# A change to a kernel

A Trainium2 kernel in raw Bass. Each change is traced through the code before it is run; then its result is given, and at the end why.

## The inputs

The reference program's inputs, by name, type and shape:

~~~text
L0_attn_a_x: float32 [8, 1024, 256]
L0_attn_a_Wqkv: float32 [256, 768]
L0_attn_a_bqkv: float32 [768]
L0_attn_a_Wout: float32 [256, 256]
L0_attn_a_bout: float32 [256]
L0_attn_a_Wgate: float32 [256, 256]
L0_attn_a_bgate: float32 [256]
L0_attn_a_pos_bias: float32 [40, 16]
L0_attn_b_W1: float32 [256, 768]
L0_attn_b_b1: float32 [768]
L0_attn_b_W2: float32 [256, 256]
L0_attn_b_b2: float32 [256]
L0_ffn_gate_w: float32 [32, 256]
L0_ffn_gate_b: float32 [32]
L0_ffn_w1: float32 [32, 257, 1024]
L0_ffn_w2: float32 [32, 1025, 256]
~~~

## The kernel

This version passes the check below. Parts that the changes do not touch are left out, as marked.

~~~python
from contextlib import ExitStack
import concourse.bass as bass
from concourse import mybir
P = 128
F32 = mybir.dt.float32
BF16 = mybir.dt.bfloat16
ALU = mybir.AluOpType
ACT = mybir.ActivationFunctionType
AX = mybir.AxisListType
B, N, D = 8, 1024, 256
NT = N // P
KD = D // P
H, HD = 16, 16
G, HG = 4, 4
PARTS = 3
PART_PAIRS = ((0, 0), (1, 1), (2, 0), (0, 1), (1, 0), (0, 2))
QK_ROWS = len(PART_PAIRS) * HD
ALL_ROWS = QK_ROWS + PARTS
NE, HE, TOPK = 32, 1024, 8
# ... lines 20 to 24 left out
def runs(which):
    out = []
    for r, pair in enumerate(PART_PAIRS):
        if out and pair[which] == out[-1][1] + out[-1][2]:
            out[-1][2] += 1
        else:
            out.append([r, pair[which], 1])
    return out
# ... lines 33 to 35 left out
    first, second = count(1), count(2)
# ... lines 37 to 58 left out
BLK = 32
# ... lines 60 to 67 left out
AT_ROWS = 32
# ... lines 69 to 105 left out
    first = [("z", 0, 0), ("zt", 0, 0), ("z", 0, 1), ("zt", 0, 1)] + projection("q", 0, 0) + projection("k", 0, 0)
# ... lines 107 to 142 left out
        elif waiting and (step[0] in ("S", "mx", "v", "zt", "ot") or step[0] == "PV" and step[4] in (3, 7)):
# ... lines 144 to 151 left out
def band_attention(nc, x, x_sb, stats, ident, w, scratch):
    BY_TOKEN, BY_RESIDUE = 4, 3
# ... lines 154 to 168 left out
    def count(name, *step):
        return nth[name, step]
    def before(b, g, back=1):
        n = b * G + g - back
        return divmod(n, G) if n >= 0 else None
    with ExitStack() as ctx:
        sb = lambda name, shape, dt=F32: ctx.enter_context(nc.sbuf_tensor("a_" + name, shape, dt))
        sem = lambda name: ctx.enter_context(nc.semaphore("a_" + name))
# ... lines 177 to 184 left out
        neg_rows = row_home[AT_ROWS:AT_ROWS + HG * PARTS, :, :]
        ident16 = sb("ident16", [P, P], BF16)
# ... lines 187 to 199 left out
        parts = sb("parts", [P, PARTS, N], BF16)
# ... lines 201 to 205 left out
        VW = HG * (HD + 1)
# ... lines 207 to 209 left out
        tops = sb("tops", [P, HG, 2, NT])
# ... lines 211 to 213 left out
        neg_max = sb("neg_max", [P, HG, NT])
        neg_parts = sb("neg_parts", [P, HG, PARTS, NT], BF16)
# ... lines 216 to 226 left out
        with ExitStack() as setup:
            ssb = lambda name, shape, dt=F32: setup.enter_context(nc.sbuf_tensor("a_" + name, shape, dt))
# ... lines 229 to 232 left out
            row = ssb("row", [1, 3, D])
# ... lines 234 to 239 left out
            with nc.Block() as block:
# ... lines 241 to 299 left out
                def _(dve):
# ... lines 301 to 309 left out
                    for n, off in enumerate(NEAR):
                        at = 2 * BLK - 1 - off
# ... lines 312 to 349 left out
        filled, taken_dve, taken_act = (sem(n) for n in ("filled", "taken_dve", "taken_act"))
        probs_ready, pv_done, ote_done, z_ready, mred_chain, gmul_done, recip_done, spread_steps = (
# ... lines 352 to 355 left out
        mrows_in = [sem(f"mrows_in{pair}") for pair in range(2)]
        stacked = [sem(f"stacked{n}") for n in range(BY_TOKEN)]
        STACK, VIN = 16 * sum(len(runs(which)) for which in range(2)), 16 * 6
# ... lines 359 to 366 left out
        with nc.Block() as block:
            @block.gpsimd
            def _(pool):
                for step in seq:
# ... lines 371 to 395 left out
                    elif kind == "turn":
                        _, b, g, pair = step
# ... lines 398 to 405 left out
            def _(sp):
                for step in seq:
                    kind = step[0]
                    if kind == "stack":
                        _, b, g, pair = step
# ... lines 411 to 415 left out
                        head = g % 2 * HG + 2 * pair
                        for m, stack in enumerate((q_near, k_near)):
                            for row, part, parts_n in runs(m):
                                src = scratch["parts_near"].ap()[b % 2, m, g // 2, head:head + 2, part:part + parts_n]
# ... lines 420 to 434 left out
                    elif kind == "vin":
# ... lines 436 to 439 left out
                        src = scratch["values"].ap()[b % 2, :, g * VW:(g + 1) * VW]
# ... lines 441 to 447 left out
            def _(pe):
# ... lines 449 to 459 left out
                def products(dst, rows, h, left, right, ahead, start):
                    for blk in range(N // BLK):
                        i, c = divmod(blk, 4)
                        lo = BLK * blk - (0 if ahead else BLK)
                        first, last = max(lo, 0), min(lo + 64, N)
                        at = 64 * i - lo
                        pe.matmul(dst[BLK * c:BLK * (c + 1), at + first:at + last], left[0][rows, h, BLK * blk:BLK * (blk + 1)],
                                  right[0][rows, h, first:last], start=start, stop=True, skip_group_check=True)
                    for r in range(LINKS):
                        pair, r2 = divmod(r, 2)
                        at = 512 + 64 * pair
# ... lines 471 to 489 left out
                for step in seq:
# ... lines 491 to 498 left out
                    elif kind == "mx":
# ... lines 500 to 507 left out
                        for kind in range(2):
                            pe.matmul(dst[:, 512 * kind:512 * (kind + 1)], ident16[:, :],
                                      bias_q[kind][:, HG * g + h, :].unsqueeze(1).to_broadcast([P, NT, 64]), start=True, stop=False,
                                      skip_group_check=True)
# ... lines 512 to 529 left out
                    elif kind == "PV":
# ... lines 531 to 536 left out
                        if k == 0:
                            for blk in range(4 * c, 4 * c + 4):
                                lo, end = BLK * blk, min(N, BLK * blk + 64)
                                while lo < end:
                                    top = min(end, (lo // 512 + 1) * 512)
                                    for h in range(HG):
                                        at = 64 * c + lo - BLK * blk
                                        ins = pe.matmul(outT_ps[BLK * h:BLK * h + HD + 1, lo:top],
                                                        v_near[:, c, blk % 4, (HD + 1) * h:(HD + 1) * (h + 1)],
                                                        probs[h][:, at:at + top - lo], start=lo in (0, 512) and blk in (0, 15), stop=False,
                                                        skip_group_check=True)
                                    lo = top
                        else:
                            for r in (2 * c, 2 * c + 1):
                                for half in range(2):
                                    for h in range(HG):
                                        at = 512 + 64 * c + 32 * half
                                        ins = pe.matmul(outT_ps[BLK * h:BLK * h + HD + 1, 512 * half + r:512 * (half + 1):LINKS],
                                                        v_far[:, r, (HD + 1) * h:(HD + 1) * (h + 1)],
                                                        probs[h][:, at:at + 32], start=False, stop=c == NT - 1,
                                                        skip_group_check=True)
# ... lines 558 to 596 left out
            def _(dve):
                for step in seq:
# ... lines 599 to 652 left out
                    elif kind in BY_DVE:
                        src = slot_of(step)
# ... lines 655 to 703 left out
            def _(act):
                def store(part, b, half, which):
                    act.wait_ge((part0_done, part1_done, part2_done)[part], count(f"part{part}", f"part{part}", b, half, which))
                    if b >= 2:
                        for g, pair in ((2 * half, 0), (2 * half, 1), (2 * half + 1, 0), (2 * half + 1, 1)):
                            n = ring(b - 2, g, pair, BY_TOKEN)
                            act.wait_ge(stacked[n], STACK * count(f"stack{n}", "stack", b - 2, g, pair))
                    act.dma_start(scratch["parts_near"].ap()[b % 2, "qk".index(which), half, :, part], parts[:, part, :]).then_inc(spilled[part], 16)
                for step in seq:
# ... lines 713 to 716 left out
                    elif kind == "S":
                        _, b, g, h = step
                        act.wait_ge(taken_dve, nth["taken_dve", step])
                        act.activation(probs[h][:, :], probs[h][:, :], ACT.Exp).then_inc(probs_ready, 1)
                    elif kind == "mt":
                        _, b, g = step
                        act.wait_ge(filled, count("filled", "mt", b, g))
                        if prev := before(b, g):
                            for rows in mrows_in:
                                act.wait_ge(rows, MROW * count("mrow", "mrow", *prev))
                        act.activation(neg_rows[:, 0, :], slot_of(step)[AT_ROWS:AT_ROWS + HG * PARTS, :], ACT.Copy).then_inc(rows_kept, 1)
                    elif kind == "ote":
                        _, b, g = step
                        act.wait_ge(pv_done, count("PV", "PV", b, g, 1, NT - 1))
                        if prev := before(b, g):
                            act.wait_ge(filled, count("filled", "ot", *prev))
                        act.activation(outT[:, :], outT_ps[:, :], ACT.Copy).then_inc(ote_done, 1)
                    elif kind == "part0":
                        _, b, half, which = step
                        act.wait_ge(taken_dve, count("taken_dve", which, b, half))
                        hold(act, spilled[0], 16 * (count("part0", *step) - 1))
                        act.activation(parts[:, 0, :], full, ACT.Copy).then_inc(part0_done, 1)
                        store(0, *step[1:])
                    elif kind == "part1":
# ... lines 741 to 743 left out
                        act.activation(parts[:, 1, :], full, ACT.Copy).then_inc(part1_done, 1)
# ... lines 745 to 747 left out
                    elif kind == "turn":
                        _, b, g, pair = step
# ... lines 750 to 752 left out
                        act.wait_ge(stacked[near], STACK * count(f"stack{near}", "stack", b, g, pair))
                        for h in range(2):
                            act.activation(k_far[far][0:QK_ROWS, h, :].rearrange("p (r a) -> p r a", r=LINKS),
                                           k_near[near][0:QK_ROWS, h, :].rearrange("p (a r) -> p r a", r=LINKS), ACT.Copy).then_inc(turned_k, 1)
                    elif kind in BY_ACT:
                        _, b, i4 = step
                        src = slot_of(step)[:, :]
# ... lines 760 to 776 left out
                        ins.then_inc(taken_act, 1)
UNITS = 5
BEATS = 4 * HG + HG // 2
SLOTS_PS = 3
DEPTH = 3
def unit_tiles(u):
    return ((u - 1, 0), (7 - u, N - P * u)) if u < 4 else ((3, 0),)
def unit_maxima(u):
    return ((NT - u, 0), (u, N - P * u)) if u < 4 else ((4, 0),)
def dense_schedule():
    def projections(b, half):
        out = []
        for which in "qk":
# ... lines 790 to 805 left out
    def pieces(b, g, u):
# ... lines 807 to 809 left out
        for n, (j, at) in enumerate(unit_tiles(u)):
            for lo, hi in ((P * (j + 1), 512), (max(512, P * (j + 1)), N)):
                if lo < hi:
                    out.append(("PV", b, g, u, n, lo, hi))
        return out
    def outputs(b):
        return [("ot", b, 3), ("at", b, 0), ("op", b, 0), ("at", b, 1), ("op", b, 1)]
    def others(b, g):
        out = [[] for _ in range(BEATS)]
        def put(steps, first, every=1):
            for n, step in enumerate(steps):
                out[first + n * every].append(step)
# ... lines 822 to 834 left out
    seq = tokens(0) + projections(0, 0) + [("stack", 0, 0)] + projections(0, 1) + [("stack", 0, 1)] + values(0)
# ... lines 836 to 838 left out
    for b in range(B):
        for g in range(G):
            ahead, after = divmod(b * G + g + 2, G), divmod(b * G + g + 1, G)
            beside = others(b, g)
            tops = maxima(*after) if after[0] < B else [[]] * BEATS
            if ahead[0] < B:
                seq.append(("stack",) + ahead)
            for n, step in enumerate(beat_units("S", b, g)):
                u, h = step[3:]
                seq.append(step)
                if h == 0:
                    left += pieces(b, g, u - 1) if u else []
                for _ in range((h > 0) if u < 4 else 1 + h):
                    if left:
                        seq.append(left.pop(0))
                        if seq[-1][3] == UNITS - 1:
                            seq.append(("ote",) + seq[-1][1:3])
                seq += tops[n] + beside[n]
# ... lines 857 to 862 stand in the diff
            "bias_rows": sb("bias_rows", [PARTS, 2, D], BF16), "ones_rows": sb("ones_rows", [PARTS, P], BF16),
            "ident16": sb("ident16", [P, P], BF16), "later": sb("later", [P, P], BF16)}
def dense_attention(nc, x_sb, stats, ident, w, scratch):
    seq = dense_schedule()
    BY_DVE = ("mx", "q", "k", "ot", "op", "mt")
    BY_ACT = ("S", "zt", "v", "at")
    nth, total = {}, {}
    for name, kinds in {"filled": BY_DVE + BY_ACT, "taken_dve": BY_DVE, "taken_act": BY_ACT, "qk": ("q", "k"), **{kind: (kind,) for kind in (
            "S", "PV", "ote", "z", "mred", "part0", "rest1", "part1", "part2", "mrow")}}.items():
# ... lines 872 to 874 left out
    for step in seq:
        name = f"spill_{step[3]}" if step[0] == "spill" else f"stack{(step[1] * G + step[2]) % DEPTH}" if step[0] == "stack" else None
# ... lines 877 to 879 left out
    def count(name, *step):
        return nth[name, step]
    def before(b, g, back=1):
        n = b * G + g - back
        return divmod(n, G) if n >= 0 else None
    def last_unit(b, g):
        return "S", b, g, UNITS - 1, HG // 2 - 1
# ... lines 887 to 890 left out
    with ExitStack() as ctx:
        sb = lambda name, shape, dt=F32: ctx.enter_context(nc.sbuf_tensor("b_" + name, shape, dt))
        sem = lambda name: ctx.enter_context(nc.semaphore("b_" + name))
# ... lines 894 to 896 left out
        V_BIAS, OUT_BIAS = range(2)
        wqk, wv, wout, bqk, bias_rows, ones_rows, ident16, later = (
            w[name] for name in ("wqk", "wv", "wout", "bqk", "bias_rows", "ones_rows", "ident16", "later"))
        stat_steps, std_ready = sem("stat_steps"), sem("std_ready")
        zb = sb("zb", [P, 4, D])
# ... lines 902 to 915 stand in the diff
        flat = sb("flat", [P, NT, D])
# ... lines 917 to 931 stand in the diff
        def probs_of(b, g, u, h):
            return probs[HG * (((b * G + g) * UNITS + u) % 2) + h]
        def stack_of(b, g):
            return (b * G + g) % DEPTH
        with nc.Block() as block:
            @block.sync
            def _(sp):
                for step in seq:
                    kind = step[0]
                    if kind == "spill":
# ... lines 942 to 944 left out
                        if b:
                            for g in (2 * half, 2 * half + 1):
                                n = stack_of(b - 1, g)
                                sp.wait_ge(stacked[n], STACK * count(f"stack{n}", "stack", b - 1, g))
                        for part in range(PARTS):
                            sp.dma_start(scratch["parts"].ap()[m, half, :, part], parts[m][:, part, :]).then_inc(spilled[m], 16)
                    elif kind == "stack":
                        _, b, g = step
                        for m, which in enumerate("qk"):
                            sp.wait_ge(spilled[m], SPILL * count(f"spill_{which}", "spill", b, g // 2, which))
                        if prev := before(b, g, DEPTH):
# ... lines 956 to 971 stand in the diff
                    if step[0] == "S" and step[3] == 0:
                        _, b, g, u, h = step
                        pool.wait_ge(taken_act, count("taken_act", *step))
                        blocks = probs_of(b, g, u, h)[:, :].rearrange("p (j q) -> p j q", q=P)
                        pool.affine_select(out=blocks, in_=blocks, compare_op=ALU.is_ge, fill=0.0, base=0,
                                           pattern=[[0, NT], [1, P]], channel_multiplier=-1).then_inc(masked, 1)
                    elif step[0] == "rest1":
                        _, b, half, which = step
                        pool.wait_ge(part0_done, count("part0", "part0", b, half, which))
                        pool.tensor_tensor(full[:, :], full[:, :], parts["qk".index(which)][:, 0, :], ALU.subtract).then_inc(rest1_done, 1)
                    elif step[0] == "part2":
# ... lines 983 to 985 left out
                        pool.tensor_tensor(parts[m][:, 2, :], full[:, :], parts[m][:, 1, :], ALU.subtract).then_inc(part2_done, 1)
            @block.tensor
            def _(pe):
                def slot_free(step):
                    n = nth["filled", step] - 1 - SLOTS_PS
                    if n >= 0:
                        by = users[n]
                        if by[0] in BY_DVE:
                            pe.wait_ge(taken_dve, nth["taken_dve", by])
                        else:
                            pe.wait_ge(taken_act, nth["taken_act", by])
                    return slot_of(step)
                for step in seq:
                    kind = step[0]
                    if step[:3] == ("mx", 0, 0) and step[3:] == (0, 0):
                        pe.wait_ge(cleared, N_CLEARED)
                    if kind in ("S", "mx"):
                        _, b, g, u, h = step
# ... lines 1004 to 1031 stand in the diff
                        begins = u == 0 and n == 0
                        if u == 0:
                            pe.wait_ge(masked, HG * (b * G + g + 1))
                        else:
                            pe.wait_ge(taken_act, count("taken_act", "S", b, g, u, HG - 1 if u < 4 else HG // 2 - 1))
                        if begins:
                            if prev := before(b, g):
                                pe.wait_ge(ote_done, count("ote", "ote", *prev))
                            pe.wait_ge(taken_act, count("taken_act", "v", b, 1))
                        for j, at in [(4 * n + i, 512 * n + P * i) for i in range(4)] if u == 0 else [unit_tiles(u)[n]]:
                            first, last = (at, at + P) if u == 0 else (lo, hi)
                            at -= P * j if u == 0 else P * (j + 1)
                            for h in range(HG):
                                src, base = (probs_of(b, g, u, h), at) if u < 4 else (probs_of(b, g, u, h // 2), at + 512 * (h % 2))
                                ins = pe.matmul(outT_ps[32 * h:32 * h + HD + 1, first:last], v1[b % 2][:, j, HG * g + h, :],
                                                src[:, base + first:base + last], start=u == 0 and j % 4 == 0, stop=u == UNITS - 1,
                                                skip_group_check=True)
# ... lines 1049 to 1057 left out
                    elif kind in ("q", "k"):
                        _, b, half = step
                        pe.wait_ge(taken_act, count("taken_act", "zt", b, 1))
# ... lines 1061 to 1067 left out
                    elif kind == "v":
                        _, b, i4 = step
                        pe.wait_ge(taken_act, count("taken_act", "zt", b, 1))
                        dst = slot_free(step)
                        for i in range(4):
                            tile = slice((4 * i4 + i) * P, (4 * i4 + i + 1) * P)
                            for kd in range(KD):
                                pe.matmul(dst[:, i * D:(i + 1) * D], zT[:, kd, tile], wv[:, kd, :, :].rearrange("p h d -> p (h d)"),
                                          start=kd == 0, stop=False)
                            ins = pe.matmul(dst[:, i * D:(i + 1) * D], ones_rows[:, :], bias_rows[:, V_BIAS, :], start=False, stop=True)
                        ins.then_inc(filled, 1)
                    elif kind == "mt":
# ... lines 1080 to 1086 stand in the diff
                        pe.wait_ge(ote_done, count("ote", "ote", b, g))
                        dst = slot_free(step)
                        for i in range(NT):
                            ins = pe.transpose(dst[:, i * P:(i + 1) * P], outT[:, i * P:(i + 1) * P], ident[:, :])
                        ins.then_inc(filled, 1)
                    elif kind == "at":
                        _, b, i4 = step
                        pe.wait_ge(taken_dve, count("taken_dve", "ot", b, G - 1))
# ... lines 1095 to 1100 left out
                    elif kind == "op":
                        _, b, i4 = step
                        pe.wait_ge(taken_act, count("taken_act", "at", b, i4))
                        dst = slot_free(step)
                        for i in range(4):
                            for kd in range(KD):
                                pe.matmul(dst[:, i * D:(i + 1) * D], flatT[:, (i * KD + kd) * P:(i * KD + kd + 1) * P], wout[:, kd, :],
                                          start=kd == 0, stop=False)
                            ins = pe.matmul(dst[:, i * D:(i + 1) * D], ones_rows[:, :], bias_rows[:, OUT_BIAS, :], start=False, stop=True)
# ... lines 1110 to 1115 stand in the diff
                    kind = step[0]
                    if kind == "z":
                        _, b, i4 = step
                        if i4 or b:
                            dve.wait_ge(filled, count("filled", "zt", b - 1 + i4, 1 - i4))
                        for i in range(4):
                            t = b * NT + 4 * i4 + i
# ... lines 1123 to 1129 stand in the diff
                        _, b, g = step
                        if (b, g) == (0, 0):
                            dve.wait_ge(cleared, N_CLEARED)
                        dve.wait_ge(taken_dve, count("taken_dve", "mx", b, g, UNITS - 1, HG // 2 - 1))
                        if prev := before(b, g):
                            dve.wait_ge(filled, count("filled", "mt", *prev))
                        for u in range(1, UNITS):
                            for tile, at in unit_maxima(u):
                                first = NT * u + at // P
                                ins = dve.tensor_reduce(neg_off[:, :, tile], tops[:, :, first:first + tile], AX.X, ALU.max, negate=True)
                        n = MRED * count("mred", *step) - MRED
                        ins.then_inc(mred_chain, 1)
                        dve.wait_ge(mred_chain, n + 1)
                        dve.scalar_tensor_tensor(out=neg_max[:, :, :], in0=tops[:, :, 0:NT], scalar=-1.0, in1=neg_off[:, :, :],
# ... lines 1144 to 1156 stand in the diff
                        for t in range(b * NT + 4 * i4, b * NT + 4 * i4 + 4):
                            dve.bn_stats(stats[:, t, :], x_sb[:, t, :])
                    elif kind in BY_DVE:
                        src = slot_of(step)
                        dve.wait_ge(filled, nth["filled", step])
                        if kind == "mx":
# ... lines 1163 to 1183 stand in the diff
                            o = src[:, :].rearrange("p (i h d) -> p i h d", i=NT, h=HG)
                            dve.reciprocal(recip[:, :, :], o[:, :, :, HD]).then_inc(recip_done, 1)
                            dve.wait_ge(recip_done, b * G + g + 1)
                            ins = dve.tensor_tensor(flat[:, :, g * HG * HD:(g + 1) * HG * HD].rearrange("p i (h d) -> p i h d", d=HD),
                                                    o[:, :, :, 0:HD], recip[:, :, :].unsqueeze(3).to_broadcast([P, NT, HG, HD]), ALU.mult)
                        elif kind == "op":
                            _, b, i4 = step
                            xt = x_sb[:, b * NT + 4 * i4:b * NT + 4 * i4 + 4, :].rearrange("p i d -> p (i d)")
                            ins = dve.tensor_tensor(xt, src[:, :], xt, ALU.add)
                        ins.then_inc(taken_dve, 1)
            @block.scalar
            def _(act):
                act.wait_ge(stat_steps, STATS_STEPS)
                act.activation(std[:, :], std[:, :], ACT.Sqrt).then_inc(std_ready, 1)
                for step in seq:
                    kind = step[0]
                    if kind == "S":
                        _, b, g, u, h = step
                        act.wait_ge(filled, nth["filled", step])
                        if u >= 2 or b or g:
                            prev = (b, g, u - 2) if u >= 2 else before(b, g) + (UNITS - 2 + u,)
                            act.wait_ge(pv_done, nth["PV", last_pieces[prev]])
                        act.activation(probs_of(b, g, u, h)[:, :], slot_of(step)[:, :], ACT.Exp).then_inc(taken_act, 1)
                    elif kind == "ote":
                        _, b, g = step
                        act.wait_ge(pv_done, nth["PV", last_pieces[b, g, UNITS - 1]])
                        if prev := before(b, g):
                            act.wait_ge(filled, count("filled", "ot", *prev))
                        act.activation(outT[:, :], outT_ps[:, :], ACT.Copy).then_inc(ote_done, 1)
                    elif kind == "part0":
                        _, b, half, which = step
                        m = "qk".index(which)
                        act.wait_ge(taken_dve, count("taken_dve", which, b, half))
                        if b or half:
                            earlier = ("spill", b, 0, which) if half else ("spill", b - 1, 1, which)
                            act.wait_ge(spilled[m], SPILL * count(f"spill_{which}", *earlier))
                        act.activation(parts[m][:, 0, :], full[:, :], ACT.Copy).then_inc(part0_done, 1)
                    elif kind == "part1":
                        _, b, half, which = step
                        act.wait_ge(rest1_done, count("rest1", "rest1", b, half, which))
                        act.activation(parts["qk".index(which)][:, 1, :], full[:, :], ACT.Copy).then_inc(part1_done, 1)
                    elif kind in ("zt", "v", "at"):
                        _, b, i4 = step
                        src = slot_of(step)[:, :]
                        act.wait_ge(filled, nth["filled", step])
                        if kind == "zt":
                            ins = act.activation(zT[:, :, i4 * 4 * P:(i4 + 1) * 4 * P].rearrange("p k (i q) -> p i k q", q=P),
                                                 src.rearrange("p (i k q) -> p i k q", i=4, k=KD), ACT.Copy)
                        elif kind == "v":
                            if not b:
                                act.wait_ge(v_cleared, 2)
                            ins = act.activation(v1[b % 2][:, 4 * i4:4 * i4 + 4, :, 0:HD], src.rearrange("p (i h d) -> p i h d", i=4, d=HD), ACT.Copy)
# ... lines 1236 to 1239 left out
                        ins.then_inc(taken_act, 1)
SLOTS = 4
QUADS = NE // 4
def ffn(nc, x_sb, stats, ident, w, scratch, tag, out=None, beside=None):
    with ExitStack() as ctx:
        sb = lambda name, shape, dt=F32: ctx.enter_context(nc.sbuf_tensor(tag + name, shape, dt))
        sem = lambda name: ctx.enter_context(nc.semaphore(tag + name))
# ... lines 1247 to 1257 left out
        w1_in = [sem(f"w1_in{n}") for n in range(SLOTS)]
        w2_in = [sem(f"w2_in{n}") for n in range(SLOTS)]
# ... lines 1260 to 1268 left out
        with ExitStack() as setup:
            ssb = lambda name, shape: setup.enter_context(nc.sbuf_tensor(tag + name, shape, F32))
# ... lines 1271 to 1273 left out
            small_in, stat_steps, std_ready, turned = (
                setup.enter_context(nc.semaphore(tag + n)) for n in ("small_in", "stat_steps", "std_ready", "turned"))
            with nc.Block() as block:
# ... lines 1277 to 1292 left out
                def _(pe):
# ... lines 1294 to 1298 left out
                    ins.then_inc(turned, 1)
                @block.vector
                def _(dve):
                    layer_norm_stats(dve, std_ready, stat_steps, stats, mv, std, rstd)
                    dve.wait_ge(turned, 1)
                    dve.tensor_copy(b1T[:, :, :].rearrange("p c e -> p (c e)"), bank[0][:, 0:HE // P * NE])
                    dve.tensor_copy(gate_wT[:, :, :].rearrange("p k e -> p (k e)"), bank[1][:, 0:KD * NE])
        with ExitStack() as choose:
            ssb = lambda name, shape: choose.enter_context(nc.sbuf_tensor(tag + name, shape, F32))
# ... lines 1308 to 1311 left out
            top, neg_max, total, inv = (ssb(n, [P, 2, m]) for n, m in (("top", TOPK), ("neg_max", 1), ("total", 1), ("inv", 1)))
# ... lines 1313 to 1324 left out
            if beside:
                row = choose.enter_context(nc.sbuf_tensor(tag + "row", [1, 2, D], F32))
# ... lines 1327 to 1332 left out
            with nc.Block() as block:
# ... lines 1334 to 1352 left out
                def _(pool):
                    if beside:
                        eye, later = dense["ident16"], dense["later"]
# ... lines 1356 to 1527 left out
        with ExitStack() as run:
# ... lines 1529 to 1534 left out
            cleared, lhs1_ready, hid_done, hid_ready, hid_turned, pre_ready, hidT_ready, out_done, out_ready, moved = (
                rsem(n) for n in ("cleared", "lhs1_ready", "hid_done", "hid_ready", "hid_turned", "pre_ready",
                                  "hidT_ready", "out_done", "out_ready", "moved"))
# ... lines 1538 to 1546 left out
            with nc.Block() as block:
                def pairs(eng, emit):
# ... lines 1549 to 1606 left out
                def _(pe):
# ... lines 1608 to 1648 left out
                    for u in range(UNITS_OUT):
                        gq, i2 = divmod(u, NT // 2)
                        for ii in range(2):
                            i = 2 * i2 + ii
                            for q in range(4):
# ... lines 1654 to 1658 left out
                                rows = slice(32 * q, 32 * q + NE)
# ... lines 1660 to 1732 left out
def build(nc, a, out):
    scratch = {f"{name}{kind}": nc.dram_tensor(f"{name}{kind}_dram", [H, rows, line], dt)
               for kind, (rows, line) in enumerate(((BLK, LINE_N), (RES, LINE_F))) for name, dt in (("line_k", F32), ("line_q", BF16))}
    scratch["values"] = nc.dram_tensor("values_dram", [2, N, H * (HD + 1)], F32)
    scratch["parts_near"] = nc.dram_tensor("parts_near_dram", [2, 2, 2, 8, PARTS, HD, N], BF16)
    scratch["parts"] = nc.dram_tensor("parts_dram", [2, 2, 8, PARTS, HD, N], BF16)
# ... lines 1739 to 1742 left out
    scratch["outputs"] = nc.dram_tensor("outputs_dram", [B, NE, D], F32)
    with (nc.sbuf_tensor("x_sb", [P, B * NT, D], F32) as x_sb, nc.sbuf_tensor("ident", [P, P], F32) as ident,
          nc.sbuf_tensor("stats", [P, B * NT, 6], F32) as stats):
# ... lines 1746 to 1769 left out
~~~

## The check

Each version is built for the chip and then run in the instruction-level simulator with its race detector on. The run must end, and the outputs must be finite and agree with the reference within bounds. A version can fail by a data race, a semaphore race, a deadlock, NaN or inf, wrong values, a read of memory that it has not written, or a refusal by the build. The simulator fills memory that was never written with NaN and refuses most reads of bytes that still belong to an earlier tile. The race detector takes semaphore waits and drains, with what follows from them, as order. Queue order serves between TensorE's matmuls and transposes, except in the row-tile case below; on another engine it does not order a compute instruction's write after an earlier compute instruction's read, whatever the distance. It also counts as data races, when nothing orders them, two engines on one PSUM bank and 32-partition quadrant, reads included; two matmuls from different row tiles of one tiling mode into one bank and quadrant; and two Pool instructions in which different Q7 cores both read or both write the same 16 partitions, the cores being counted from each operand's start partition. A wait on an engine's compute instruction covers its earlier compute instructions. Most reads of SBUF or PSUM bytes last written under another tensor's name are refused, padding included.

## Change 1, to the kernel above

~~~diff
--- before.py
+++ after.py
@@ -857,6 +857,28 @@
             left += pieces(b, g, UNITS - 1)
     seq += left + [("ote", B - 1, G - 1)]
     return seq + outputs(B - 1) + [("stats", B - 1, i4) for i4 in range(2)]
+LEADING, SMALL = ((0, 0), (1, 0), (0, 1)), ((2, 0), (1, 1), (0, 2))
+LEAD_ROWS = len(LEADING) * HD
+SIDES = 2
+MAX_ROW = (2 * LEAD_ROWS, 0)
+LEAD_ROW = (0, 64)
+SIDE_ROWS = (2 * LEAD_ROWS + PARTS, 64 + LEAD_ROWS)
+def side_runs(which, side):
+    first, pairs = (0, LEADING + SMALL) if side == 0 else (64 - LEAD_ROWS, SMALL + LEADING)
+    out = []
+    for r, pair in enumerate(pairs):
+        if out and pair[which] == out[-1][1] + out[-1][2]:
+            out[-1][2] += 1
+        else:
+            out.append([first + r * HD, pair[which], 1])
+    return out
+def maxima_pieces(u, c):
+    out = []
+    for tile, at in unit_maxima(u):
+        lo, hi = max(at, 512 * c), min(at + P * tile, 512 * c + 512)
+        if lo < hi:
+            out.append((tile, lo - 512 * c, lo - at, hi - at))
+    return out
 def dense_constants(nc, ctx):
     sb = lambda name, shape, dt=F32: ctx.enter_context(nc.sbuf_tensor("b_" + name, shape, dt))
     return {"wqk": sb("wqk", [P, 2, KD, H, HD]), "wv": sb("wv", [P, KD, H, HD]), "wout": sb("wout", [P, KD, D]), "bqk": sb("bqk", [P, 2, 2]),
@@ -902,14 +924,14 @@
         zT = sb("zT", [P, KD, N])
         full = sb("full", [P, N])
         parts = [sb(f"parts{m}", [P, PARTS, N], BF16) for m in range(2)]
-        q_stack = [sb(f"q_stack{n}", [ALL_ROWS, HG, N], BF16) for n in range(DEPTH)]
-        k_stack = [sb(f"k_stack{n}", [ALL_ROWS, HG, N], BF16) for n in range(DEPTH)]
+        q_stack = [sb(f"q_stack{n}", [max(SIDE_ROWS), HG, N], BF16) for n in range(DEPTH)]
+        k_stack = [sb(f"k_stack{n}", [max(SIDE_ROWS), HG, N], BF16) for n in range(DEPTH)]
         v1 = [sb(f"v1_{n}", [P, NT, H, HD + 1]) for n in range(2)]
         probs = [sb(f"probs{n}", [P, N]) for n in range(2 * HG)]
         tops = sb("tops", [P, HG, 4 * NT + NT // 2])
         neg_off = sb("neg_off", [P, HG, NT])
         neg_max = sb("neg_max", [P, HG, NT])
-        neg_parts = sb("neg_parts", [P, PARTS, HG, NT], BF16)
+        neg_parts = sb("neg_parts", [P, SIDES, PARTS, HG // SIDES, NT], BF16)
         neg_rows = sb("neg_rows", [PARTS * HG * NT, P], BF16)
         outT = sb("outT", [P, N])
         recip = sb("recip", [P, NT, HG])
@@ -917,15 +939,15 @@
         flatT = sb("flatT", [P, N])
         slots = [ctx.enter_context(nc.psum_tensor(f"b_slot{n}", [P, N], F32)) for n in range(SLOTS_PS)]
         outT_ps = ctx.enter_context(nc.psum_tensor("b_outT_ps", [P, N], F32))
-        cleared, v_cleared, filled, taken_dve, taken_act = (sem(n) for n in ("cleared", "v_cleared", "filled", "taken_dve", "taken_act"))
+        cleared, q_cleared, v_cleared, filled, taken_dve, taken_act = (sem(n) for n in ("cleared", "q_cleared", "v_cleared", "filled", "taken_dve", "taken_act"))
         masked, pv_done, ote_done, z_ready, mred_chain, mred_done, recip_done = (
             sem(n) for n in ("masked", "pv_done", "ote_done", "z_ready", "mred_chain", "mred_done", "recip_done"))
         part0_done, rest1_done, part1_done, part2_done, mrows_in = (
             sem(n) for n in ("part0_done", "rest1_done", "part1_done", "part2_done", "mrows_in"))
         spilled = [sem(f"spilled{n}") for n in range(2)]
         stacked = [sem(f"stacked{n}") for n in range(DEPTH)]
-        SPILL, STACK = 16 * PARTS, 16 * sum(len(runs(which)) for which in range(2))
-        N_CLEARED = DEPTH + 2
+        SPILL, STACK = 16 * PARTS, 16 * sum(len(side_runs(which, side)) for which in range(2) for side in range(SIDES))
+        N_CLEARED = 2 * DEPTH + 2
         MRED = 5
         def slot_of(step):
             return slots[(nth["filled", step] - 1) % SLOTS_PS]
@@ -956,16 +978,26 @@
                             sp.wait_ge(filled, count("filled", *last_unit(*prev)))
                         n = stack_of(b, g)
                         for m, stack in enumerate((q_stack, k_stack)):
-                            for row0, part, parts_n in runs(m):
-                                src = scratch["parts"].ap()[m, g // 2, g % 2 * HG:(g % 2 + 1) * HG, part:part + parts_n]
-                                sp.dma_start(stack[n][row0 * HD:(row0 + parts_n) * HD, :, :],
-                                             src.rearrange("h a d n -> (a d) h n")).then_inc(stacked[n], 16)
+                            for side in range(SIDES):
+                                heads = slice(2 * side, 2 * side + 2)
+                                for row, part, parts_n in side_runs(m, side):
+                                    src = scratch["parts"].ap()[m, g // 2, g % 2 * HG + 2 * side:g % 2 * HG + 2 * side + 2, part:part + parts_n]
+                                    sp.dma_start(stack[n][row:row + parts_n * HD, heads, :],
+                                                 src.rearrange("h a d n -> (a d) h n")).then_inc(stacked[n], 16)
                     elif kind == "mrow":
                         _, b, g = step
+                        if (b, g) == (0, 0):
+                            sp.wait_ge(q_cleared, DEPTH)
                         sp.wait_ge(taken_dve, count("taken_dve", "mt", b, g))
-                        sp.dma_start(q_stack[stack_of(b, g)][QK_ROWS:ALL_ROWS, :, :], neg_rows[:, :]).then_inc(mrows_in, 16)
+                        for side in range(SIDES):
+                            row, turned = MAX_ROW[side], PARTS * HG * NT // SIDES
+                            sp.dma_start(q_stack[stack_of(b, g)][row:row + PARTS, 2 * side:2 * side + 2, :],
+                                         neg_rows[turned * side:turned * (side + 1), :]).then_inc(mrows_in, 16)
             @block.gpsimd
             def _(pool):
+                for stack in q_stack:
+                    pool.memset(stack[0:64 - LEAD_ROWS, 2:HG, :], 0.0).then_inc(q_cleared, 1)
+                pool.wait_ge(q_cleared, DEPTH)
                 for n in range(2):
                     pool.memset(v1[n][:, :, :, :], 1.0).then_inc(v_cleared, 1)
                 for step in seq:
@@ -1004,28 +1036,39 @@
                         n = stack_of(b, g)
                         if u == 0 and h == 0:
                             if kind == "S":
-                                pe.wait_ge(mrows_in, 16 * count("mrow", "mrow", b, g))
+                                pe.wait_ge(mrows_in, 16 * SIDES * count("mrow", "mrow", b, g))
                             else:
                                 pe.wait_ge(stacked[n], STACK * count(f"stack{n}", "stack", b, g))
                         dst = slot_free(step)
-                        own, other, rows = (k_stack[n], q_stack[n], ALL_ROWS) if kind == "S" else (q_stack[n], k_stack[n], QK_ROWS)
-                        if u == 0:
-                            for c in range(2 if kind == "mx" else 0):
-                                pe.matmul(dst[:, 512 * c:512 * (c + 1)], ident16[:, :], later[:, :].unsqueeze(1).to_broadcast([P, 4, P]),
-                                          start=True, stop=False, skip_group_check=True)
+                        if kind == "mx":
+                            if u == 0:
+                                for side in range(SIDES):
+                                    pe.matmul(dst[:, 512 * side:512 * (side + 1)], ident16[:, :], later[:, :].unsqueeze(1).to_broadcast([P, 4, P]),
+                                              start=True, stop=False, skip_group_check=True)
+                            c, pair = divmod(h, 2)
+                            blocks = [(4 * c + i, P * i, P * (4 * c + i), P * (4 * c + i) + P) for i in range(4)] if u == 0 else maxima_pieces(u, c)
+                            for tile, at, lo, hi in blocks:
+                                for side in range(SIDES):
+                                    rows, head = slice(LEAD_ROW[side], LEAD_ROW[side] + LEAD_ROWS), pair + 2 * side
+                                    ins = pe.matmul(dst[:, 512 * side + at:512 * side + at + hi - lo], q_stack[n][rows, head, P * tile:P * tile + P],
+                                                    k_stack[n][rows, head, lo:hi], start=u > 0, stop=True, skip_group_check=True)
+                        elif u == 0:
+                            rows = slice(0, SIDE_ROWS[h // 2])
                             for tile in range(NT):
                                 mine = slice(P * tile, P * tile + P)
-                                ins = pe.matmul(dst[:, mine], own[0:rows, h, mine], other[0:rows, h, mine], start=kind == "S", stop=True,
+                                ins = pe.matmul(dst[:, mine], k_stack[n][rows, h, mine], q_stack[n][rows, h, mine], start=True, stop=True,
                                                 skip_group_check=True)
-                        for head, base in ((h, 0),) if 0 < u < 4 else ((2 * h, 0), (2 * h + 1, 512)) if u else ():
-                            for tile, at in (unit_tiles if kind == "S" else unit_maxima)(u):
-                                at += base
-                                lo, end = (P * tile + P, N) if kind == "S" else (0, P * tile)
-                                while lo < end:
-                                    top = min(end, lo + 512 - at % 512)
-                                    ins = pe.matmul(dst[:, at:at + top - lo], own[0:rows, head, P * tile:P * tile + P],
-                                                    other[0:rows, head, lo:top], start=True, stop=True)
-                                    at, lo = at + top - lo, top
+                        else:
+                            for head, base in ((h, 0),) if u < 4 else ((2 * h, 0), (2 * h + 1, 512)):
+                                rows = slice(0, SIDE_ROWS[head // 2])
+                                for tile, at in unit_tiles(u):
+                                    at += base
+                                    lo = P * tile + P
+                                    while lo < N:
+                                        top = min(N, lo + 512 - at % 512)
+                                        ins = pe.matmul(dst[:, at:at + top - lo], k_stack[n][rows, head, P * tile:P * tile + P],
+                                                        q_stack[n][rows, head, lo:top], start=True, stop=True)
+                                        at, lo = at + top - lo, top
                         ins.then_inc(filled, 1)
                     elif kind == "PV":
                         _, b, g, u, n, lo, hi = step
@@ -1080,7 +1123,7 @@
                         _, b, g = step
                         pe.wait_ge(mred_done, count("mred", "mred", b, g))
                         dst = slot_free(step)
-                        pe.transpose(dst[:, :].bitcast(BF16)[0:PARTS * HG * NT, 0:P], neg_parts[:, :, :, :].rearrange("p a h i -> p (a h i)"),
+                        pe.transpose(dst[:, :].bitcast(BF16)[0:PARTS * HG * NT, 0:P], neg_parts[:, :, :, :, :].rearrange("p s a h i -> p (s a h i)"),
                                      ident16[:, :]).then_inc(filled, 1)
                     elif kind == "ot":
                         _, b, g = step
@@ -1110,6 +1153,9 @@
                         ins.then_inc(filled, 1)
             @block.vector
             def _(dve):
+                def clear_keys(stack):
+                    dve.memset(stack[MAX_ROW[0]:MAX_ROW[0] + PARTS, 0:2, :], 1.0).then_inc(cleared, 1)
+                    dve.memset(stack[0:64 - LEAD_ROWS, 2:HG, :], 1.0).then_inc(cleared, 1)
                 layer_norm_stats(dve, std_ready, stat_steps, stats, mv, std, rstd)
                 dve.wait_ge(stat_steps, STATS_STEPS + 1)
                 for step in seq:
@@ -1123,7 +1169,7 @@
                             ins = dve.tensor_scalar(zb[:, i, :], x_sb[:, t, :], mv[:, t, 0:1], rstd[:, t:t + 1], ALU.subtract, ALU.mult)
                         ins.then_inc(z_ready, 1)
                         if (b, i4) == (0, 1):
-                            dve.memset(k_stack[0][QK_ROWS:ALL_ROWS, :, :], 1.0).then_inc(cleared, 1)
+                            clear_keys(k_stack[0])
                             dve.memset(outT_ps[:, :], 0.0).then_inc(cleared, 1)
                             dve.memset(neg_off[:, :, :], -LOWEST).then_inc(cleared, 1)
                     elif kind == "mred":
@@ -1144,13 +1190,14 @@
                                                  op0=ALU.mult, op1=ALU.min).then_inc(mred_chain, 1)
                         n += 1
                         dve.wait_ge(mred_chain, n + 1)
-                        dve.tensor_copy(neg_parts[:, 0, :, :], neg_max[:, :, :]).then_inc(mred_chain, 1)
+                        by_side = neg_max[:, :, :].rearrange("p (s h) i -> p s h i", s=SIDES)
+                        dve.tensor_copy(neg_parts[:, :, 0, :, :], by_side).then_inc(mred_chain, 1)
                         dve.wait_ge(mred_chain, n + 2)
-                        dve.tensor_tensor(neg_max[:, :, :], neg_max[:, :, :], neg_parts[:, 0, :, :], ALU.subtract).then_inc(mred_chain, 1)
+                        dve.tensor_tensor(by_side, by_side, neg_parts[:, :, 0, :, :], ALU.subtract).then_inc(mred_chain, 1)
                         dve.wait_ge(mred_chain, n + 3)
-                        dve.tensor_copy(neg_parts[:, 1, :, :], neg_max[:, :, :]).then_inc(mred_chain, 1)
+                        dve.tensor_copy(neg_parts[:, :, 1, :, :], by_side).then_inc(mred_chain, 1)
                         dve.wait_ge(mred_chain, n + 4)
-                        dve.tensor_tensor(neg_parts[:, 2, :, :], neg_max[:, :, :], neg_parts[:, 1, :, :], ALU.subtract).then_inc(mred_done, 1)
+                        dve.tensor_tensor(neg_parts[:, :, 2, :, :], by_side, neg_parts[:, :, 1, :, :], ALU.subtract).then_inc(mred_done, 1)
                     elif kind == "stats":
                         _, b, i4 = step
                         dve.wait_ge(taken_dve, count("taken_dve", "op", b, i4))
@@ -1163,21 +1210,22 @@
                             _, b, g, u, h = step
                             if u == 0 and h == 0 and (prev := before(b, g)):
                                 dve.wait_ge(mred_done, count("mred", "mred", *prev))
-                            out = tops[:, h, NT * u:NT * u + NT] if u < 4 else tops[:, 2 * h:2 * h + 2, 4 * NT:4 * NT + NT // 2]
-                            src = src[:, :].rearrange("p (c k) -> p c k", k=P) if u < 4 else src[:, :].rearrange("p (h c k) -> p h c k", h=2, k=P)
-                            ins = dve.tensor_reduce(out, src, AX.X, ALU.max)
+                            c, pair = divmod(h, 2)
+                            first = NT * u + NT // 2 * c
+                            ins = dve.tensor_reduce(tops[:, pair:HG:2, first:first + NT // 2],
+                                                    src[:, :].rearrange("p (h c k) -> p h c k", h=SIDES, k=P), AX.X, ALU.max)
                         elif kind in ("q", "k"):
                             _, b, half = step
                             m = "qk".index(kind)
                             if (kind, b, half) == ("k", 0, 0):
                                 for stack in k_stack[1:]:
-                                    dve.memset(stack[QK_ROWS:ALL_ROWS, :, :], 1.0).then_inc(cleared, 1)
+                                    clear_keys(stack)
                             hold(dve, part2_done, count("qk", *step) - 1)
                             ins = dve.tensor_scalar(full[:, :], src[:, :], bqk[:, m, half:half + 1], None, ALU.add)
                         elif kind == "mt":
                             _, b, g = step
                             if prev := before(b, g):
-                                dve.wait_ge(mrows_in, 16 * count("mrow", "mrow", *prev))
+                                dve.wait_ge(mrows_in, 16 * SIDES * count("mrow", "mrow", *prev))
                             ins = dve.tensor_copy(neg_rows[:, :], src[:, :].bitcast(BF16)[0:PARTS * HG * NT, 0:P])
                         elif kind == "ot":
                             _, b, g = step
~~~

### Trace

1. Hunks in order.
 - Constants: LEAD_ROWS = 48, MAX_ROW = (96, 0), LEAD_ROW = (0, 64), SIDE_ROWS = (99, 112), plus `side_runs` and `maxima_pieces`.
 - Buffers: `q_stack` and `k_stack` grow from 99 to 112 rows, and `neg_parts` becomes [P, 2, 3, 2, 8].
 - Semaphores: `q_cleared` is new, and STACK and N_CLEARED are recomputed.
 - SP: stack DMAs run per side, and `mrow` is two DMAs behind a `q_cleared` wait.
 - Pool: three memsets of `q_stack[0:16, 2:4]`.
 - PE: `mx` runs on 48-row operands, one side per PSUM half; `S` uses 99 or 112 rows. `mt` takes the new view.
 - DVE: `clear_keys`, `by_side` views, `tops` strided by head, waits of `16 * SIDES`.

2. Row layout. Side 0 (heads 0, 1), from row 0: q parts 0,1,0,2,1,0 and k parts 0,0,1,0,1,2. The q runs are [0,0,2],[32,0,1],[48,2,1],[64,1,1],[80,0,1], five in all. The k runs are [0,0,1],[16,0,2],[48,0,3], three in all. Side 1 starts at 16: q parts 2,1,0,0,1,0 give [16,2,1],[32,1,1],[48,0,1],[64,0,2],[96,0,1]; k parts 0,1,2,0,0,1 give [16,0,3],[64,0,1],[80,0,2]. Both sides pair the same six products. STACK = 16 × 16 = 256, and the loop issues exactly 16 DMAs.

3. Is every row read by `S` written? Side 0 reads 0..98: DMA fills 0..95, `mrow` fills q 96..98, and `clear_keys` sets k 96..98 to 1. Side 1 reads 0..111: DMA fills 16..111. The q rows 0..15 are zeroed by Pool and 0..2 then get the maxima; k rows 0..15 are 1. Rows 3..15 add 0 × 1 = 0. No NaN row remains, and the last run ends at 112, inside the tensor.

4. Does anything order Pool's zeros before the maxima DMA and before PE? At (0, 0) SP executes `sp.wait_ge(q_cleared, DEPTH)`, 3 against three increments, before its first `mrow`. Later `mrow` DMAs follow it in SP's program. For heads 2 and 3, PE reads rows 0..15 of q only in `S`, after `mrows_in`, whose increments come from DMAs issued past that wait. Stack DMAs touch rows from 16 for heads 2 and 3, so they do not meet the memset. The memset operands all start at partition 0, so core 0 alone writes those 16 partitions; `pool.wait_ge(q_cleared, DEPTH)` also separates them from the `v1` memsets.

5. `cleared`: `clear_keys(k_stack[0])` gives 2, `outT_ps` 1, `neg_off` 1, and the two other stacks 4. That is 8 = 2·3 + 2. PE waits for it at the first `mx`, and DVE waits for it at the first `mred`. The key memsets occupy [96:99, 0:2] and [0:16, 2:4], bytes no stack DMA writes. Their starts, 96 and 0, are quadrant starts.

6. `mx`, u = 0. For h = 0: c = 0, pair = 0, with heads 0 and 2. Tiles 0..3 go to columns 0..511 for side 0 and 512..1023 for side 1. For h = 3: c = 1, pair = 1, with heads 1 and 3, tiles 4..7. The mask matmul has `start=True` over each bank, so the block matmuls with `start=False` accumulate on all 512 columns.

7. `mx`, u = 1, c = 1: pieces (7, 0, 512, 896) and (1, 384, 0, 128), so 512 columns are filled. u = 3, c = 1: (5, 0, 512, 640) and (3, 128, 0, 384), also full. u = 4 has h = 0, 1 by `last_unit`, so c = 0 and the piece is (4, 0, 0, 512). A second `start=True` in a bank clears bits, not data, and each piece is one matmul, so earlier pieces survive.

8. Row tiles. Rows 0..47 and 64..111 lie in different row tiles, and queue order does not serve between those. Do both write one bank? Side 0 writes `512 * 0 + at` and side 1 `512 * 1 + at`, with at + width ≤ 512. A slot is 4 KiB, so these are two banks. Another step reaches the slot only after `slot_free` waits for its reader. The 128-row mask matmul before them in one bank is another tiling mode, the same mixture as 128-row matmuls followed by the 3-row `ones_rows` matmul in `v`; both the stated collision rule and the Trainium skill's PSUM page restrict the hazard to row tiles of one mode.

9. Does `filled` on the last side 1 matmul cover side 0? The Trainium skill's TensorE page states that concurrent MATMULs complete in program order, so an increment on the last is sound. The DVE reader is covered.

10. DVE reduction: out `tops[:, pair:4:2, first:first + 4]` is [P, 2, 4] and the source view is [P, 2, 4, 128]. Half 0 is head `pair` and half 1 is head `pair + 2`, matching PE. For u = 4, first = 32 and the end is 36 = the row's size. `mred` reads at `NT * u + at // P`, the same positions. Each reduction reads one source from PSUM. The last `mx` index and its count are unchanged.

11. `mred`: `by_side` has three free dims, [2, 2, 8]; `neg_parts[:, :, k]` has the same. The `ot` multiply already uses three free dims in `tensor_tensor`. All `mred_chain` waits stay at n + 1 to n + 4 with MRED = 5. The write of `neg_parts` is behind the earlier `mt` wait on `filled`.

12. `mt` and `mrow`: transposed rows run (s, a, h, i), 96 of them. `turned` = 48; rows 48·side onward, read linearly, are (a, h, i, p), which matches [3 rows, 2 heads, 1024]. Each group increments `mrows_in` by 32, and both waits use 32 × count. Can a later group's increments meet PE's wait early? The next `mrow` needs the next `mt` taken, and DVE first waits for 32 × the previous count. That rules it out.

13. Reuse of a stack after three groups: line 956 waits for `filled` of the last `S` unit of (b, g) − 3 before any new DMA, and the two `mrow` DMAs come later on SP. The next group's additions to `stacked[n]` also lie behind that wait, after PE consumed the earlier count.

14. Values. `mx` now sees only products (0,0), (1,0), (0,1). Is an inexact maximum harmful? The same rounded offset enters numerator and denominator, since `S` adds it before Exp and column HD of `v1` sums the same probabilities. The omitted products are small, so Exp stays near or below 1. `S` keeps all six products, merely in another row order.

15. Space: per-partition bytes of the stacks and `neg_parts` (192 B) do not change; one semaphore is added. The uses of `q_stack` in omitted lines are not visible.

16. No fault was found. The riskiest access is the pair of 48-row `mx` matmuls from two row tiles, closed by `dst[:, 512 * side + at:...]`, which keeps each in its own bank. Next is `S` reading q rows 0..15, closed by `sp.wait_ge(q_cleared, DEPTH)` and `mrows_in`. The forecast is that this version will pass, with some residue for how mixed row-tile shapes in one bank are judged.

Verdict before the run: it passes the check (chance of passing: 86 in 100).

### Result

The version passed the check. It also gave the right result on a Trainium2 chip.

## Why change 1 passed

A near version failed with a semaphore race:

~~~text
SemaphoreRace: DVE (I-43506) increments semaphore 190:b_cleared from 3 to 4 and is not ordered after Pool (I-32833)'s wait for it >= 3, which can be met by Pool (I-32829) (incremented it to 1), Pool (I-32830) (incremented it to 2), Pool (I-32831) (incremented it to 3) and also by Pool (I-32829) (incremented it to 1), Pool (I-32830) (incremented it to 2) and this update: on hardware the wait may pass after either.
~~~

From that version to this one:

~~~diff
--- before.py
+++ after.py
@@ -940,5 +940,5 @@
         slots = [ctx.enter_context(nc.psum_tensor(f"b_slot{n}", [P, N], F32)) for n in range(SLOTS_PS)]
         outT_ps = ctx.enter_context(nc.psum_tensor("b_outT_ps", [P, N], F32))
-        cleared, v_cleared, filled, taken_dve, taken_act = (sem(n) for n in ("cleared", "v_cleared", "filled", "taken_dve", "taken_act"))
+        cleared, q_cleared, v_cleared, filled, taken_dve, taken_act = (sem(n) for n in ("cleared", "q_cleared", "v_cleared", "filled", "taken_dve", "taken_act"))
         masked, pv_done, ote_done, z_ready, mred_chain, mred_done, recip_done = (
             sem(n) for n in ("masked", "pv_done", "ote_done", "z_ready", "mred_chain", "mred_done", "recip_done"))
@@ -948,5 +948,5 @@
         stacked = [sem(f"stacked{n}") for n in range(DEPTH)]
         SPILL, STACK = 16 * PARTS, 16 * sum(len(side_runs(which, side)) for which in range(2) for side in range(SIDES))
-        N_CLEARED = 3 * DEPTH + 2
+        N_CLEARED = 2 * DEPTH + 2
         MRED = 5
         def slot_of(step):
@@ -987,4 +987,6 @@
                     elif kind == "mrow":
                         _, b, g = step
+                        if (b, g) == (0, 0):
+                            sp.wait_ge(q_cleared, DEPTH)
                         sp.wait_ge(taken_dve, count("taken_dve", "mt", b, g))
                         for side in range(SIDES):
@@ -995,6 +997,6 @@
             def _(pool):
                 for stack in q_stack:
-                    pool.memset(stack[0:64 - LEAD_ROWS, 2:HG, :], 0.0).then_inc(cleared, 1)
-                pool.wait_ge(cleared, DEPTH)
+                    pool.memset(stack[0:64 - LEAD_ROWS, 2:HG, :], 0.0).then_inc(q_cleared, 1)
+                pool.wait_ge(q_cleared, DEPTH)
                 for n in range(2):
                     pool.memset(v1[n][:, :, :, :], 1.0).then_inc(v_cleared, 1)
~~~

The easiest place to break is the clearing of q rows 0..15. Pool zeroes them, then SP writes rows 0..2 by DMA, while DVE clears key rows in the same period. What holds is a counter of its own. `q_cleared` receives exactly DEPTH = 3 increments, all from `pool.memset(stack[0:64 - LEAD_ROWS, 2:HG, :], 0.0).then_inc(q_cleared, 1)`, so `pool.wait_ge(q_cleared, DEPTH)` and SP's wait before the first `mrow` can only mean that all three memsets are done. DVE's 2 + 1 + 1 + 4 = 8 increments stay on `cleared`, equal to `N_CLEARED = 2 * DEPTH + 2`.

In the near version both groups used `cleared`, with 3 · 3 + 2 = 11 in all. PE's wait for the full 11 was sound, but Pool waited for only 3. The message gives both ways to reach 3: three Pool increments, or two Pool increments and one by DVE that nothing orders after Pool's wait. The rule, a threshold that different increments can meet because one that the wait did not count is ordered neither after the wait nor after the increments it counted, fits the message and the check. The near version also lacked SP's explicit wait at the first `mrow`; the message does not speak of it, and its effect alone was not run.

The trace in hindsight. The forecast was right. Step 4 decided it: "3 against three increments" on `q_cleared`, with step 5's recount of 8 on `cleared`. It did not spell out that sharing one counter would be the danger. Step 8 says the PSUM page does "restrict the hazard to row tiles of one mode": the page's measurement concerns one tiling mode, but the vendor sentence it quotes forbids different row tiles to access one bank at the same time. The check's own rule has the restriction. The separate banks for the two sides in step 8 hold. The simulator pass settles the checker's view of the mixed shapes; the chip run gave the right result but proves no general rule. The recounts of 16 DMAs and 256 in step 2, of 36 in step 10 and of 96 rows in step 12 hold.

To carry over. When a change adds memsets on a second engine, check that every wait below a semaphore's full total can be met by one set of increments only, each other increment being ordered after the wait or after the increments it counts; a partial count on a counter shared by two unordered engines does not say whose work is done.
